# A change to a kernel

A Trainium2 kernel in raw Bass. Each change is traced through the code before it is run; then its result is given, and at the end why.

## The inputs

From the reference program:

~~~python
kernel_name = 'mk_xattn_ffn_d2_seqx_r4_1a9d7b'
~~~

The reference program's inputs, by name, type and shape:

~~~text
x: float32 [4, 512, 512]
ctx_1024: float32 [4, 512, 256]
L0_xattn_in_proj_w: float32 [512, 256]
L0_xattn_conv_w: float32 [512, 4]
L0_xattn_conv_b: float32 [512]
L0_xattn_x_proj_w: float32 [48, 512]
L0_xattn_dt_proj_w: float32 [512, 16]
L0_xattn_dt_proj_b: float32 [512]
L0_xattn_A_log: float32 [512, 16]
L0_xattn_D: float32 [512]
L0_ffn_gate_weight: float32 [64, 512]
L0_ffn_gate_up_proj: float32 [64, 384, 512]
L0_ffn_down_proj: float32 [64, 512, 192]
L0_ffn_similarity: float32 [64, 64]
L1_xattn_Wq: float32 [512, 2048]
L1_xattn_Wk: float32 [256, 2048]
L1_xattn_Wv: float32 [256, 2048]
L1_xattn_Wo: float32 [2048, 512]
L1_xattn_gq: float32 [128]
L1_xattn_gk: float32 [128]
L1_ffn_w1: float32 [2048, 512]
L1_ffn_w2: float32 [512, 2048]
~~~

## The kernel

This version passes the check below. Parts that the changes do not touch are left out, as marked.

~~~python
import concourse.bass as bass
from concourse import mybir
from contextlib import ExitStack
FP32 = mybir.dt.float32
F32R = mybir.dt.float32r
BF16 = mybir.dt.bfloat16
I32 = mybir.dt.int32
U32 = mybir.dt.uint32
ALU = mybir.AluOpType
ACT = mybir.ActivationFunctionType
AX = mybir.AxisListType
P = 128
BATCH, SEQ, DM = 4, 512, 512
ST = SEQ // P
NT = BATCH * ST
EPS = 1e-5
CD = 256
KC = CD // P
DI = 512
EC = DI // P
DS = 16
DR = 16
TAPS = 4
G = 2
NG = DS // G
NE, TOPK, SELK, THRESH = 64, 8, 4, 0.5
FI = 192
KD = DM // P
WS = 4
MAXT = BATCH * SEQ * TOPK // P + NE
MINT = BATCH * SEQ * TOPK // P
FILLS, FILL, FILL_Y = BATCH * NG // 2 - 1, 14, 5
# ... lines 33 to 39 stand in the diff
FN = DM * DF // P
MAGIC = 1.5 * 2.0 ** 23
QMAX = 127.0
def ds1(i):
    return bass.ds(i, 1)
def pool_waits(pool, c, sem, value):
    pool.wait_ge(sem, value).then_inc(c.pool_passed, 1)
def wait(eng, sem, value):
    if not isinstance(value, int) or value > 0:
        eng.wait_ge(sem, value)
def words(x):
    return x.bitcast(FP32)
def kv_step(s):
    return s // (ST * ST), s // ST % ST, s % ST
def kv_product(pe, out, m, s):
    b, t, hg = kv_step(s)
    n = 0
    for k in range(KC):
        for x, w in ((0, 0), (0, 1), (1, 0)):
            mm = pe.matmul(out, m.ctx_t[:, b, x, k, t * P:(t + 1) * P], m.w_kv[w][:, k, hg * DM:(hg + 1) * DM],
                           start=n == 0, stop=n == 3 * KC - 1)
            n += 1
# ... lines 62 to 67 stand in the diff
    def __init__(self, nc, ctx):
        self.nc, self.ctx = nc, ctx
    def sb(self, name, shape, dt=FP32):
        return self.ctx.enter_context(self.nc.sbuf_tensor(name, shape, dt))
    def ps(self, name, shape, dt=FP32):
        return self.ctx.enter_context(self.nc.psum_tensor(name, shape, dt))
    def sem(self, name):
        return self.nc.alloc_semaphore(name)
# ... lines 76 to 85 left out
def norm_statistics(nc, c, tag, loads=(), first=0):
    with ExitStack() as ctx:
# ... lines 88 to 98 left out
        def _(dve):
            with dve.Fori(first, NT) as t:
                dve.bn_stats(bn6[:, ds1(t), :].rearrange("p a b -> p (a b)"),
                             c.X[:, ds1(t), :].rearrange("p a b -> p (a b)")).then_inc(stats_made, 1)
            dve.wait_ge(stats_made, NT - first)
# ... lines 104 to 117 left out
def state_space(nc, c, m, d):
    with ExitStack() as ctx:
# ... lines 120 to 123 left out
        GROUPS = BATCH * STEPS // 2
# ... lines 125 to 173 left out
        def slot(x, n):
# ... lines 175 to 178 left out
        def _(sp):
# ... lines 180 to 213 left out
            for g in range(GROUPS):
# ... lines 215 to 223 left out
                for dram, skip, n in ((m.rows_dram, 0, FILLS * FILL), (m.y_dram, MINT, FILLS * FILL_Y)):
                    first, last = g * n // GROUPS, (g + 1) * n // GROUPS
# ... lines 226 to 230 left out
        def _(pe):
            def project(b, ec, out):
                pe.wait_ge(ctx_loaded[b % 2], b // 2 * 16 + 16)
                for k in range(KC):
                    mm = pe.matmul(out[:, :], w_in[:, k, ec * P:(ec + 1) * P], ctx_t[:, b % 2, k, :],
                                   start=k == 0, stop=k == KC - 1)
                mm.then_inc(x_made, 1)
            def convolve(ec, out):
                for k in range(TAPS):
                    mm = pe.matmul(out[:, :], conv_diag[:, ec * TAPS + k, :], x_pad[:, ec, k:k + SEQ],
                                   start=k == 0, stop=k == TAPS - 1)
                mm.then_inc(conv_done, 1)
            def project_u(b, out):
                pe.wait_ge(u_made, b * EC + EC)
                for ec in range(EC):
                    mm = pe.matmul(out[0:DR + 2 * DS, :], w_x[:, ec, :], u[:, b % 2, ec, :], start=ec == 0, stop=ec == EC - 1)
                mm.then_inc(dbc_made, 1)
# ... lines 248 to 275 left out
            def also(b, s):
# ... lines 277 to 357 left out
            for q in range(BATCH * STEPS):
# ... lines 359 to 367 left out
                for g in range(G):
                    mm = pe.matmul(ps_y[e][:, :], c.ident[:, :], c_state[:, q % 2, g, :], start=False, stop=False)
                mm.then_inc(product_used, 1)
# ... lines 371 to 373 left out
            last = BATCH * EC
            pe.wait_ge(x_added, last - 2)
# ... lines 376 to 378 left out
        def _(act):
# ... lines 380 to 433 left out
            def also(b, s):
# ... lines 435 to 499 left out
            last = BATCH * EC
# ... lines 501 to 503 left out
        def _(pool):
            def waits(sem, value):
                if value > 0:
                    pool_waits(pool, c, sem, value)
# ... lines 508 to 535 left out
        def _(dve):
# ... lines 537 to 566 left out
            def make_du(b, ec, out):
# ... lines 568 to 572 left out
                dve.tensor_tensor(out=slot(du, n), in0=out[:, :], in1=slot(u, n), op=ALU.mult).then_inc(du_made, 1)
# ... lines 574 to 599 left out
            def also(b, s):
                n, nb = b * EC, b + 1
                if b == 0 and s == 0:
                    dens(0, (2, 3))
                    boths((2, 3))
                if b == 0 and s == 1:
                    rests((2, 3))
                if b == 0 and s == 2:
                    deltas((2, 3))
                if b == 0 and s == 3:
                    dus((2, 3))
                if b and s == 0:
                    apply_gate(n - 2)
                    make_du(b, 3, bank[1])
                if b and s == 1:
                    apply_gate(n - 1)
                if s == PAIR - 1:
                    apply_gate(n)
                if s == PAIR:
                    apply_gate(n + 1)
                if nb == BATCH:
                    return
                if s == 26:
                    dens(nb, (0, 1))
                if s == 28:
                    make_du(nb, 0, bank[0])
                if s == 29:
                    make_du(nb, 1, bank[1])
                if s == 30:
                    dens(nb, (2, 3))
                if s == 31:
                    make_du(nb, 2, bank[0])
# ... lines 632 to 678 left out
def router_logits(nc, c, m, d):
    with ExitStack() as ctx:
# ... lines 681 to 691 left out
        flat = lambda x: x.rearrange("p k l -> p (k l)")
# ... lines 693 to 696 left out
        def _(pool):
            for i, (src, out, here) in enumerate(pieces):
                pool_waits(pool, c, kv_high, i + 1)
# ... lines 700 to 709 left out
        def _(pe):
            pe.wait_ge(m.gate_loaded, 16)
            for t in range(NT + 1):
# ... lines 713 to 720 left out
                if t >= 1:
# ... lines 722 to 725 left out
                    for k in range(KD):
                        mm = pe.matmul(ps_l[s % 2][:, :], xn_t[:, s % 2, k, :], w_gate[:, k, :],
                                       start=k == 0, stop=k == KD - 1)
                    mm.then_inc(logits_made, 1)
        @block.scalar
        def _(act):
            def high(src, out, here):
                act.wait_ge(here, 16)
                act.activation(out[0], src, ACT.Copy).then_inc(kv_high, 1)
# ... lines 735 to 744 left out
def route(nc, c, m, d):
    with ExitStack() as ctx:
# ... lines 747 to 752 left out
        before = p.sb("before", [P, P], BF16)
# ... lines 754 to 760 left out
        first = p.sb("first", [P, NT, NE], BF16)
        primary, second = p.sb("primary", [P, NT, NE], BF16), p.sb("second", [P, NT, NE], BF16)
# ... lines 763 to 792 left out
        def _(sp):
            sp.dma_start(m.raw_wk[:, :, :], d["w_k"].rearrange("(k p) n -> p k n", p=P)).then_inc(m.wk_here, 16)
            for s in range(KVS):
                b, t, hg = kv_step(s)
                sp.wait_ge(v_kept, s + 1)
                sp.dma_start(m.v_dram[b, t, hg, :, :], v_out[s % VB][:, :]).then_inc(v_stored[s % VB], 16)
# ... lines 799 to 801 left out
        def _(pool):
# ... lines 803 to 815 left out
            pool.wait_ge(m.sim_loaded, 16)
            pool.affine_select(out=m.sim[:, :], in_=m.sim[:, :], compare_op=ALU.not_equal, fill=1.0,
                               base=0, pattern=[[-1, NE]], channel_multiplier=1).then_inc(consts, 1)
# ... lines 819 to 825 stand in the diff
            act.activation(m.logits[:, :, :], m.logits[:, :, :], ACT.Exp).then_inc(exp_done, 1)
            for s in range(KVS):
                act.wait_ge(v_made, s + 1)
                if s >= VB:
                    act.wait_ge(v_stored[s % VB], 16 * (s // VB))
                act.activation(v_out[s % VB][:, :], ps_v[s % VB][:, :], ACT.Copy).then_inc(v_kept, 1)
        @block.vector
        def _(dve):
            n = [0]
            def link(ins):
                n[0] += 1
                ins.then_inc(dve_step, 1)
                dve.wait_ge(dve_step, n[0])
            def spread(x, last=NE):
                return x.rearrange("p (a b) -> p a b", b=1).broadcast_to([x.shape[0], x.shape[1], last])
            link(dve.tensor_reduce(most[:, :], m.logits[:, :, :], AX.X, ALU.max))
            dve.tensor_tensor(out=m.logits[:, :, :], in0=m.logits[:, :, :], in1=spread(most[:, :]),
                              op=ALU.subtract).then_inc(shifted, 1)
# ... lines 844 to 873 left out
            dve.sem_inc(chosen_made, 1)
# ... lines 875 to 905 left out
            dve.sem_inc(all_made, 1)
# ... lines 907 to 949 left out
        def _(pe):
# ... lines 951 to 957 left out
            for t in range(NT):
# ... lines 959 to 961 left out
                mm = pe.matmul(ps_sc[:, :], second[:, t, :], ones[:, 0:1], **st)
            mm.then_inc(counted, 1)
# ... lines 964 to 976 left out
            for h in range(2):
                mm = pe.matmul(ps_te[:, h * P:(h + 1) * P], te[:, h:h + 1], c.ident[:, :], start=True, stop=True)
            mm.then_inc(te_turned, 1)
            values(37, KVS)
def dispatch(nc, c, m, d):
    with ExitStack() as ctx:
        p = Pipe(nc, ctx)
        block = ctx.enter_context(nc.Block())
        KB = 8
        G4, NG4 = ST, BATCH
        raw = m.raw_wk
        g_q, g_k, gain = p.sb("g_q", [P, 1]), p.sb("g_k", [P, 1]), p.sb("gain", [P, 1])
        sq = p.sb("kv_sq", [P, G4, DM])
        ssum, rs = p.sb("kv_ssum", [P, 2, NH]), p.sb("kv_rs", [P, 2, NH])
        half, slope = p.sb("kv_half", [P, NH], I32), p.sb("kv_slope", [P, NH])
        k_n = p.sb("kv_kn", [P, G4, DM])
        k_out = p.sb("kv_k", [P, G4, DM])
# ... lines 994 to 996 left out
        k_made, k_squared, summed = p.sem("kv_k_made"), p.sem("kv_squared"), p.sem("kv_summed")
        k_summed = p.sem("kv_k_summed")
        rooted, k_normed = p.sem("kv_rooted"), p.sem("kv_k_normed")
# ... lines 1000 to 1010 stand in the diff
                    if g >= 1:
                        for s, n in steps(hg, g - 1):
                            second(hg, s, n)
        @block.sync
        def _(sp):
            with nc.allow_non_contiguous_dma(reason="one value a partition"):
                sp.dma_start(g_q[:, :], d["g_q"].rearrange("(p a) -> p a", a=1)).then_inc(gains, 16)
# ... lines 1018 to 1035 stand in the diff
            def product(hg, s, n):
                pe.wait_ge(k_kept, s + 1)
                pe.wait_ge(raw_low, hg + 1)
                b, t, i = n // ST, n % ST, 0
                for k in range(KC):
                    for x, w in ((0, 0), (0, 1), (1, 0)):
                        mm = pe.matmul(ps_k[n % KB][:, :], m.ctx_t[:, b, x, k, t * P:(t + 1) * P],
                                       m.w_kv[w][:, k, bass.ds(hg * DM, DM)], start=i == 0, stop=i == 3 * KC - 1)
                        i += 1
                mm.then_inc(k_made, 1)
            def turn(hg, s, n):
                pe.wait_ge(k_normed, s + 1)
                for h in range(ST):
                    tr = pe.transpose(ps_k[n % KB][:, h * P:(h + 1) * P], k_n[:, n % G4, h * P:(h + 1) * P],
# ... lines 1050 to 1053 left out
        def _(act):
            act.sem_inc(k_kept, KB)
            act.sem_inc(k_summed, G4 // 2)
            def square(hg, s, n):
                act.wait_ge(k_made, s + 1)
                if n % 2 == 0:
                    act.wait_ge(summed, hg * (NT // 2) + n // 2 + 1)
                    act.activation(sq[:, n % G4, :], ps_k[n % KB][:, :], ACT.Square).then_inc(k_squared, 1)
                    return
                act.wait_ge(k_summed, hg * (NT // 2) + n // 2 + 1)
                for h in range(ST):
                    i = n % G4 * ST + h
                    a = act.activation(sq[:, n % G4, h * HD:(h + 1) * HD], ps_k[n % KB][:, h * HD:(h + 1) * HD],
                                       ACT.Square, accum_out=ssum[:, n // G4 % 2, i:i + 1])
                a.then_inc(k_summed, 1)
            def keep(hg, s, n):
# ... lines 1070 to 1084 stand in the diff
                x, y = ssum[:, g % 2, :], rs[:, g % 2, :]
                done = [0]
                def link(ins):
                    done[0] += 1
                    ins.then_inc(rooted, 1)
                    dve.wait_ge(rooted, (hg * NG4 + g) * ROOT_STEPS + done[0])
                link(dve.tensor_scalar(out=x, in0=x, scalar1=HD * EPS, scalar2=None, op0=ALU.add))
# ... lines 1092 to 1102 left out
            for hg in range(ST):
                of = slice(hg * DM, (hg + 1) * DM)
                dve.wait_ge(raw_high, hg + 1)
                dve.tensor_tensor(out=m.w_kv[1][:, :, of], in0=raw[:, :, of], in1=m.w_kv[0][:, :, of],
                                  op=ALU.subtract).then_inc(raw_low, 1)
            dve.wait_ge(gains, 32)
            dve.scalar_tensor_tensor(out=gain[:, :], in0=g_q[:, :], scalar=HD ** 0.5, in1=g_k[:, :],
                                     op0=ALU.mult, op1=ALU.mult).then_inc(gain_made, 1)
            with dve.Fori(0, ST) as hg:
                for g in range(NG4):
                    for n in range(g * G4, (g + 1) * G4, 2):
                        dve.wait_ge(k_squared, hg * (NT // 2) + n // 2 + 1)
                        dve.tensor_reduce(ssum[:, g % 2, n % G4 * ST:(n % G4 + 1) * ST], by_head(sq[:, n % G4, :]),
                                          AX.X, ALU.add).then_inc(summed, 1)
                    dve.wait_ge(summed, (hg * NG4 + g + 2) * (G4 // 2))
                    dve.wait_ge(k_summed, (hg * NG4 + g + 2) * (G4 // 2))
                    root(hg, g)
                    for s, n in steps(hg, g):
                        dve.wait_ge(k_turned, s + 1)
                        dve.tensor_tensor(out=by_head(k_n[:, n % G4, :]), in0=by_head(ps_k[n % KB][:, :]),
# ... lines 1123 to 1141 stand in the diff
        ps_h = [p.ps(f"ps_h{i}", [FI // 2, 2 * P]) for i in range(2)]
# ... lines 1143 to 1155 stand in the diff
        part, sums, totals = p.sb("ff_part", [P, 2 * NC]), p.sb("ff_sums", [P, 2]), p.sb("ff_totals", [P, 2])
        every, scale = p.sb("ff_every", [P, 2 * P]), p.sb("ff_scale", [P, 2])
        ff_loaded = [p.sem(f"ff_loaded{i}") for i in range(RS)]
# ... lines 1159 to 1163 left out
        def ff_chunk(n):
            i, k = n // NC % 2, n % NC
# ... lines 1166 to 1170 left out
        rows_turned = p.sem("rows_turned")
        rows_high, rows_low = p.sem("rows_high"), p.sem("rows_low")
        gu_made = p.sem("gu_made")
# ... lines 1174 to 1180 stand in the diff
            return eng.value_load(m.table[0:1, T_PAIRS:T_PAIRS + 1], min_val=NE // 2, max_val=MAXT // 2)
        @block.gpsimd
        def _(pool):
            def load_raw(e, slot):
# ... lines 1185 to 1191 stand in the diff
                if not first:
# ... lines 1193 to 1256 stand in the diff
            def load(i, par):
                sp.dma_start(rows[par][:, :], m.rows_dram[bass.ds(i * P, P), :]).then_inc(rows_loaded[par], 16)
            sp.sem_inc(y_stored[0], 16)
            sp.sem_inc(y_stored[1], 16)
# ... lines 1261 to 1265 left out
            def store(i, par):
                sp.wait_ge(y_made, i + 3)
                sp.dma_start(m.y_dram[bass.ds(i * P, P), :], y[par][:, :]).then_inc(y_stored[par], 16)
# ... lines 1269 to 1277 left out
            for par in range(2):
                sp.wait_ge(y_stored[par], np * 16 + 16).then_inc(ended, 1)
                sp.wait_ge(rows_loaded[par], np * 16 + 16).then_inc(ended, 1)
        @block.tensor
        def _(pe):
            for s in (gu_made, hid_turned, out_made):
                pe.sem_inc(s, 2)
# ... lines 1285 to 1291 left out
            def gate_up(i, par, e, slot):
                pe.wait_ge(gu_ready, e + 1)
# ... lines 1294 to 1296 left out
                for k in range(KD):
                    for x, w in ((0, 0), (0, 1), (1, 0)):
                        mm = pe.matmul(ps_gu[par][:, :], rows_t[par][x][:, k, :],
                                       w_gu[w][:, ds1(slot), k, :].rearrange("p a f -> p (a f)"),
                                       start=n == 0, stop=n == 3 * KD - 1)
                        n += 1
                mm.then_inc(gu_made, 1)
            def turn_hidden(i, par):
                pe.wait_ge(hid_made, i + 3)
                pe.wait_ge(hid_t_made, i + 1)
                for k in range(2):
                    tr = pe.transpose(ps_h[par][:, k * P:(k + 1) * P],
                                      hid[par][:, k * FI // 2:(k + 1) * FI // 2], c.ident[:, :])
                tr.then_inc(hid_turned, 1)
            def down(i, par, e, slot):
# ... lines 1312 to 1321 stand in the diff
            gate_up(0, 0, 0, 0)
            turn_rows(1, 0, 1)
            with pe.Fori(0, np) as j:
                word = pe.value_load(m.table[0:1, ds1(j)], min_val=0, max_val=(1 << 3 * EB) - 1)
                of_tile = [word & (NE - 1), (word >> EB) & (NE - 1), word >> 2 * EB]
                slots = [e & (WS - 1) for e in of_tile]
# ... lines 1328 to 1333 left out
            turn_hidden(np * 2, 0)
        @block.scalar
        def _(act):
            act.sem_inc(rows_high, 2)
            def keep_rows(i, par):
                act.wait_ge(rows_turned, i + 1)
# ... lines 1340 to 1345 stand in the diff
                act.activation(silu_g[par][:, :], ps_gu[par][:, 0:FI], ACT.Silu).then_inc(silu_made, 1)
            def load_ff(n):
                if n >= 2 * NC + RS:
                    act.wait_ge(tern_made, n - 2 * NC - RS + 1)
# ... lines 1350 to 1352 left out
                to = raw_ff[:, n % RS, :]
                act.dma_start(to.rearrange("p (k n) -> p k n", k=parts) if parts else to, src)\
# ... lines 1355 to 1365 left out
            def store_ff(q):
                act.wait_ge(tern_made, q + 1)
                act.dma_start(c.ternary_dram[q // NC][:, q % NC * CH:(q % NC + 1) * CH], tern[:, q % 2, :])\
                    .then_inc(tern_stored[q % 2], 16)
            def ternary(j, par):
# ... lines 1371 to 1380 left out
                if j == NC + 5 and par == 0:
# ... lines 1382 to 1385 left out
                if q >= 1 and par == 1:
                    store_ff(q - 1)
                    if q - 1 + RS < 2 * NC:
                        load_ff(2 * NC + q - 1 + RS)
            np = pairs(act)
            keep_rows(0, 0)
            silu(0, 0)
            keep_rows(1, 1)
# ... lines 1394 to 1408 stand in the diff
        def _(dve):
            for s in (hid_made, hid_t_made, y_made, rows_low):
                dve.sem_inc(s, 2)
            def low_rows(i, par):
                dve.wait_ge(rows_high, i + 3)
                flat = lambda x: x[:, :, :].rearrange("p k l -> p (k l)")
                dve.tensor_tensor(out=flat(rows_t[par][1]), in0=ps_x[par][:, :], in1=flat(rows_t[par][0]),
                                  op=ALU.subtract).then_inc(rows_low, 1)
            def hidden(i, par):
                dve.wait_ge(silu_made, i + 1)
# ... lines 1419 to 1429 stand in the diff
                dve.tensor_copy(y[par][:, :], ps_o[par][:, :]).then_inc(y_made, 1)
            np = pairs(dve)
# ... lines 1432 to 1438 stand in the diff
                ins.then_inc(scale_step, 1)
                dve.wait_ge(scale_step, steps[0])
            def ternary(j, par):
                q = j - AHEAD + 2 * NC
                if j == NC + 3 and par == 0:
                    dve.wait_ge(abs_made, 2 * NC)
                    dve.tensor_reduce(sums[:, :], part[:, :].rearrange("p (i n) -> p i n", i=2), AX.X, ALU.add)\
                        .then_inc(sums_made, 1)
                if j == NC + 6 and par == 0:
# ... lines 1448 to 1452 left out
                    dve.sem_inc(scale_made, 1)
# ... lines 1454 to 1465 left out
            def both(j, also):
                for par in range(2):
                    i = j * 2 + par
# ... lines 1469 to 1475 stand in the diff
                both(j, True)
            with dve.Fori(AHEAD, np) as j:
                both(j, False)
def attention(nc, c, m, d):
    with ExitStack() as ctx:
        p = Pipe(nc, ctx)
        block = ctx.enter_context(nc.Block())
        HG = 4
        U = 2 * HG
        NPP = BATCH * NH // U
        NU = BATCH * NH
        w_q = p.sb("w_q", [P, 2, 2, KD, HD], F32R)
        w_o = p.sb("w_o", [P, 2, HG, 2, DM], F32R)
# ... lines 1489 to 1508 left out
        f_arrived = [p.sem(f"f_arrived{i}") for i in range(2 * TOPK)]
# ... lines 1510 to 1517 left out
        ps_o, ps_y = p.ps("ps_o", [P, SEQ]), p.ps("ps_yo", [P, DM])
# ... lines 1519 to 1554 left out
        def _(sp):
# ... lines 1556 to 1560 left out
            def load_kv(u):
                b, h = u // NH, u % NH
                wait(sp, k_low, u - 1)
                hg, n = h // ST, h % ST * HD
                sp.dma_start(raw_k[:, u % 2, :].rearrange("p (t l) -> p t l", t=ST),
                             m.k_dram[b, :, hg, :, n:n + HD].rearrange("t p l -> p t l")).then_inc(kv_loaded[u % 2], 16)
                wait(sp, v_low, u - 1)
                sp.dma_start(raw_v[:, u % 2, :].rearrange("p (t l) -> p t l", t=ST),
                             m.v_dram[b, :, hg, :, n:n + HD].rearrange("t p l -> p t l")).then_inc(kv_loaded[u % 2], 16)
# ... lines 1570 to 1585 left out
        def _(pe):
            def product(out, terms):
                n = 3 * len(terms)
                i = 0
                for lhs, rhs in terms:
                    for a, b in ((0, 0), (0, 1), (1, 0)):
                        mm = pe.matmul(out, lhs[a], rhs[b], start=i == 0, stop=i == n - 1)
# ... lines 1593 to 1598 left out
            def q_product(pp, k):
# ... lines 1600 to 1604 left out
                product(ps_q[:, :], [((w_q[:, par, 0, i, :], w_q[:, par, 1, i, :]), (moving(b, 0, i), moving(b, 1, i)))
                                     for i in range(KD)]).then_inc(q_made, 1)
            def q_sums(pp, k):
# ... lines 1608 to 1610 left out
                for t in range(ST):
                    mm = pe.matmul(ps_b[:, t:t + 1], q_sq[:, t * P:(t + 1) * P], ones[:, 0:1], start=True, stop=True)
                mm.then_inc(qsum_made, 1)
# ... lines 1614 to 1700 left out
        def _(act):
            def copy(out, in_, sem, **kw):
                act.activation(out, in_, ACT.Copy, **kw).then_inc(sem, 1)
# ... lines 1704 to 1747 left out
            def token_part(pp, k):
                tok = token_tile(pp * U + k, 2)
                if tok:
                    act.wait_ge(t_turned, tok[0] + 1)
                    b = tok[1] // ST
                    wait(act, q_made, NH * (b - 1))
# ... lines 1754 to 1782 left out
        def _(pool):
            def waits(sem, value):
                pool_waits(pool, c, sem, value)
# ... lines 1786 to 1863 left out
        def _(dve):
# ... lines 1865 to 1961 left out
            def prologue(dve):
                def combine(t):
                    for k in range(TOPK):
                        n = t * TOPK + k
                        dve.wait_ge(f_arrived[t % 2 * TOPK + k], 16 * (t // 2 + 1))
# ... lines 1967 to 1970 left out
                    dve.wait_ge(f_added, (t + 1) * TOPK)
# ... lines 1972 to 2032 left out
def feed_forward(nc, c, m, out):
    with ExitStack() as ctx:
# ... lines 2035 to 2044 left out
        ps_h = [p.ps(f"ps_fh{i}", [P, SEQ]) for i in range(4)]
# ... lines 2046 to 2069 left out
        def _(pe):
# ... lines 2071 to 2076 left out
            def up(t, par):
                pe.wait_ge(xq_kept, t + 1)
                for n in range(4):
                    wait(pe, gelu_made, t * 4 + n - 3)
                    for k in range(KD):
                        mm = pe.matmul(ps_h[n][:, :], xq_t[par][:, k, :], m.w1q[:, k, n * SEQ:(n + 1) * SEQ],
                                       start=k == 0, stop=k == KD - 1)
                    mm.then_inc(h_made, 1)
# ... lines 2085 to 2092 left out
            def down(t, par):
# ... lines 2094 to 2096 left out
                for k in range(KF):
                    if k % 8 == 0:
                        pe.wait_ge(hq_kept, t * 2 + k // 8 + 1)
                    mm = pe.matmul(ps_y[:, :], hq_t[:, k, :], m.w2q[:, k, :], start=k == 0, stop=k == KF - 1)
                mm.then_inc(y_made, 1)
# ... lines 2102 to 2105 left out
        def _(act):
# ... lines 2107 to 2118 left out
            def behind(t, par):
                wait(act, y_made, t)
                for i in range(2):
                    act.wait_ge(hq_turned, t * 2 + i + 1)
                    act.activation(hq_t[:, i * 8:(i + 1) * 8, :].rearrange("p k l -> p (k l)"), ps_t[i][:, :],
                                   ACT.Copy).then_inc(hq_kept, 1)
# ... lines 2125 to 2130 left out
        def _(pool):
            def part(t, par):
                pool_waits(pool, c, h_clipped, t + 1)
                if t >= 2:
                    pool_waits(pool, c, hq_turned, (t - 1) * 2)
                pool.tensor_scalar(out=hq[par][:, 0:DF // 2], in0=hf[par][:, 0:DF // 2], scalar1=-MAGIC, scalar2=1.0,
                                   op0=ALU.add, op1=ALU.mult).then_inc(hq_made, 1)
                pool_waits(pool, c, h_half_clipped, t + 1)
# ... lines 2139 to 2142 left out
        def _(dve):
            def link(t, n, ins):
                ins.then_inc(step, 1)
# ... lines 2146 to 2167 left out
            def hidden_scales(t, par):
# ... lines 2169 to 2171 left out
                dve.sem_inc(h_scaled, 1)
# ... lines 2173 to 2192 left out
def program(nc, d, out, stages=STAGES):
    with ExitStack() as ctx:
# ... lines 2195 to 2213 left out
        if stages >= 2:
# ... lines 2215 to 2225 left out
            with nc.cleanup_on_exit():
                with ExitStack() as first:
# ... lines 2228 to 2232 left out
                    m.ctx_t = q.sb("kv_ctx", [P, BATCH, 2, KC, SEQ], F32R)
                    m.w_kv = [q.sb(f"kv_w{i}", [P, KC, NH * HD], F32R) for i in range(2)]
                    with ExitStack() as raws:
                        q = Pipe(nc, raws)
                        m.raw_wv = q.sb("raw_wv", [P, KC, NH * HD])
                        m.raw_ctx = q.sb("raw_ctx", [P, BATCH, KC * SEQ])
                        m.wv_here, m.ctx_here = q.sem("wv_here"), q.sem("ctx_here")
                        m.w_gate, m.gate_loaded = q.sb("w_gate", [P, KD, NE]), q.sem("gate_loaded")
                        norm_statistics(nc, c, "n1", [
                            (m.w_gate[:, :, :], d["gate_w"].rearrange("(k p) e -> p k e", p=P), m.gate_loaded),
                            (m.sim[:, :], d["similarity"], m.sim_loaded),
                            (m.raw_wv[:, :, :], d["w_v"].rearrange("(k p) n -> p k n", p=P), m.wv_here),
                            (m.raw_ctx[:, :, :].rearrange("p b (k l) -> p (b k) l", k=KC),
# ... lines 2246 to 2252 stand in the diff
        if stages >= 3:
            with nc.cleanup_on_exit():
                attention(nc, c, m, d)
            moe.close()
        if stages >= 4:
            m.w1q = p.sb("w1q", [P, KD, DF], BF16)
# ... lines 2259 to 2262 left out
            norm_statistics(nc, c, "n3", loads, first=(BATCH - 1) * ST)
# ... lines 2264 to 2300 left out
~~~

## The check

Each version is built for the chip and then run in the instruction-level simulator with its race detector on. The run must end, and the outputs must be finite and agree with the reference within bounds. A version can fail by a data race, a semaphore race, a deadlock, NaN or inf, wrong values, a read of memory that it has not written, or a refusal by the build. The simulator fills memory that was never written with NaN and refuses most reads of bytes that still belong to an earlier tile. The race detector takes semaphore waits and drains, with what follows from them, as order. Queue order serves between TensorE's matmuls and transposes, except in the row-tile case below; on another engine it does not order a compute instruction's write after an earlier compute instruction's read, whatever the distance. It also counts as data races, when nothing orders them, two engines on one PSUM bank and 32-partition quadrant, reads included; two matmuls from different row tiles of one tiling mode into one bank and quadrant; and two Pool instructions in which different Q7 cores both read or both write the same 16 partitions, the cores being counted from each operand's start partition. A wait on an engine's compute instruction covers its earlier compute instructions. Most reads of SBUF or PSUM bytes last written under another tensor's name are refused, padding included.

## Change 1, to the kernel above

~~~diff
--- before.py
+++ after.py
@@ -33,7 +33,7 @@
 T_END, T_PAIRS = P, P + NE
 EB = (NE - 1).bit_length()
 NH, HD = 16, 128
-EARLY = 26
+EARLY, FLYING = 26, 2
 KVS = BATCH * (SEQ // P) * (NH * HD // DM)
 DF = 2048
 KF = DF // P
@@ -62,6 +62,7 @@
     return mm
 def send(pool, m, n):
     k, t = n // NT, n % NT
+    wait(pool, m.sent[n % FLYING], 16 * (n // FLYING))
     return pool.indirect_dma_start(m.rows_dram, bass.IndirectOffsetOnAxis(ap=m.pos[:, k, t:t + 1], axis=0),
                                    m.xn[:, t, :], None)
 class Pipe:
@@ -819,7 +820,7 @@
             for n in range(EARLY):
                 if n % NT == 0:
                     pool_waits(pool, c, pos_made, n // NT + 1)
-                send(pool, m, n).then_inc(m.sent, 16)
+                send(pool, m, n).then_inc(m.sent[n % FLYING], 16)
         @block.scalar
         def _(act):
             act.wait_ge(shifted, 1)
@@ -1000,11 +1001,20 @@
         k_turned, k_kept = p.sem("kv_k_turned"), p.sem("kv_k_kept")
         k_stored = [p.sem(f"kv_k_stored{i}") for i in range(G4)]
         ROOT_STEPS = 12
+        raw_w = p.sb("raw_aw", [P, 2, 2, DM])
+        out_w = p.sb("out_aw", [P, 2, 2, 2, DM], F32R)
+        aw_loaded = [p.sem("aw_loaded0"), p.sem("aw_loaded1")]
+        aw_stored = [p.sem("aw_stored0"), p.sem("aw_stored1")]
+        aw_high, aw_low = p.sem("aw_high"), p.sem("aw_low")
+        def pair_no(hg, r):
+            return hg * ST + r
         def steps(hg, g):
             return [(hg * NT + g * G4 + t, g * G4 + t) for t in range(G4)]
-        def rolled(eng, first, second):
+        def rolled(eng, first, second, also=None):
             with eng.Fori(0, ST) as hg:
                 for g in range(NG4 + 1):
+                    if also and g >= 1:
+                        also(hg, g - 1)
                     if g < NG4:
                         for s, n in steps(hg, g):
                             first(hg, s, n)
@@ -1018,18 +1028,47 @@
                 sp.dma_start(g_k[:, :], d["g_k"].rearrange("(p a) -> p a", a=1)).then_inc(gains, 16)
             for i in range(G4):
                 sp.sem_inc(k_stored[i], 16)
+            for i in range(2):
+                sp.sem_inc(aw_stored[i], 32)
+            def load_heads(hg, r):
+                sp.wait_ge(aw_low, pair_no(hg, r) + 1)
+                for h in range(2):
+                    head, to = hg * ST + r % 2 * 2 + h, raw_w[:, r % 2, h, :]
+                    if r < 2:
+                        ins = sp.dma_start(to.rearrange("p (k n) -> p k n", k=KD),
+                                           d["w_q"][bass.ds(head, 1), :, :].rearrange("a p (k n) -> (a p) k n", k=KD))
+                    else:
+                        ins = sp.dma_start(to, d["w_o"][bass.ds(head * HD, HD), :])
+                    ins.then_inc(aw_loaded[r % 2], 16)
+            def store_heads(hg, r):
+                sp.wait_ge(aw_low, pair_no(hg, r) + 3)
+                for h in range(2):
+                    head = bass.ds(hg * ST + r % 2 * 2 + h, 1)
+                    to = (m.wq_dram[head, :, :, :, :].rearrange("a p x k n -> (a p) (x k n)") if r < 2 else
+                          m.wo_dram[head, :, :, :].rearrange("a p x n -> (a p) (x n)"))
+                    sp.dma_start(to, words(out_w[:, r % 2, h, :, :].rearrange("p x n -> p (x n)")))\
+                        .then_inc(aw_stored[r % 2], 16)
             with sp.Fori(0, ST) as hg:
                 for n in range(NT):
+                    if n % G4 == 0:
+                        load_heads(hg, n // G4)
+                    if n in (8, 12):
+                        store_heads(hg, (n - 8) // G4)
                     sp.wait_ge(k_kept, hg * NT + n + 1 + KB)
                     sp.dma_start(m.k_dram[n // ST, n % ST, ds1(hg), :, :].rearrange("a p l -> (a p) l"),
                                  k_out[:, n % G4, :]).then_inc(k_stored[n % G4], 16)
+                store_heads(hg, 2)
+                store_heads(hg, 3)
             for i in range(G4):
                 sp.wait_ge(k_stored[i], 16 * KVS // G4 + 16)
+            for i in range(2):
+                sp.wait_ge(aw_stored[i], 32 * ST * 2 + 32)
         @block.gpsimd
         def _(pool):
             for n in range(EARLY, NT * TOPK):
-                send(pool, m, n).then_inc(m.sent, 16)
-            pool.wait_ge(m.sent, 16 * NT * TOPK)
+                send(pool, m, n).then_inc(m.sent[n % FLYING], 16)
+            for i in range(FLYING):
+                pool.wait_ge(m.sent[i], 16 * NT * TOPK // FLYING)
         @block.tensor
         def _(pe):
             pe.sem_inc(k_turned, G4)
@@ -1070,15 +1109,24 @@
                 act.wait_ge(k_turned, s + 1 + G4)
                 act.wait_ge(k_stored[n % G4], (hg * NG4 + n // G4) * 16 + 16)
                 act.activation(k_out[:, n % G4, :], ps_k[n % KB][:, :], ACT.Copy, scale=gain[:, 0:1]).then_inc(k_kept, 1)
+            def heads_high(hg, r):
+                act.wait_ge(aw_loaded[r % 2], hg * 64 + r // 2 * 32 + 32)
+                act.wait_ge(aw_stored[r % 2], hg * 64 + r // 2 * 32 + 32)
+                act.activation(out_w[:, r % 2, :, 0, :], raw_w[:, r % 2, :, :], ACT.Copy).then_inc(aw_high, 1)
             act.wait_ge(m.wk_here, 16)
             for hg in range(ST):
                 of = slice(hg * DM, (hg + 1) * DM)
                 act.activation(m.w_kv[0][:, :, of], raw[:, :, of], ACT.Copy).then_inc(raw_high, 1)
             act.wait_ge(gain_made, 1)
-            rolled(act, square, keep)
+            rolled(act, square, keep, heads_high)
         @block.vector
         def _(dve):
             dve.sem_inc(summed, G4 // 2)
+            dve.sem_inc(aw_low, 2)
+            def heads_low(hg, r):
+                dve.wait_ge(aw_high, pair_no(hg, r) + 1)
+                dve.tensor_tensor(out=out_w[:, r % 2, :, 1, :], in0=raw_w[:, r % 2, :, :], in1=out_w[:, r % 2, :, 0, :],
+                                  op=ALU.subtract).then_inc(aw_low, 1)
             def by_head(x):
                 return x.rearrange("p (h n) -> p h n", h=ST)
             def root(hg, g):
@@ -1123,19 +1171,22 @@
                                           in1=rs[:, g % 2, n % G4 * ST:(n % G4 + 1) * ST]
                                           .rearrange("p (h n) -> p h n", n=1).broadcast_to([P, ST, HD]),
                                           op=ALU.mult).then_inc(k_normed, 1)
+                    heads_low(hg, g)
 def experts(nc, c, m, d):
     with ExitStack() as ctx:
         p = Pipe(nc, ctx)
         block = ctx.enter_context(nc.Block())
         raw_gu = [p.sb(f"raw_gu{i}", [P, KD * 2 * FI]) for i in range(WS)]
         w_gu = p.sb("w_gu_high", [P, WS, KD, 2 * FI], F32R), p.sb("w_gu_low", [P, WS, KD, 2 * FI], F32R)
-        w_dn = p.sb("w_dn", [FI // 2, WS, 2, DM])
+        raw_dn = p.sb("raw_dn", [FI // 2, WS, 2 * DM])
+        w_dn = (p.sb("w_dn_high", [FI // 2, WS, 2, DM], F32R), p.sb("w_dn_low", [FI // 2, WS, 2, DM], F32R))
         rows = [p.sb(f"rows{i}", [P, DM]) for i in range(2)]
         rows_t = [(p.sb(f"rows_t_high{i}", [P, KD, P], F32R), p.sb(f"rows_t_low{i}", [P, KD, P], F32R))
                   for i in range(2)]
         silu_g = [p.sb(f"silu_g{i}", [P, FI]) for i in range(2)]
         hid = [p.sb(f"hid{i}", [P, FI]) for i in range(2)]
-        hid_t = [p.sb(f"hid_t{i}", [FI // 2, 2, P]) for i in range(2)]
+        hid_t = [(p.sb(f"hid_t_high{i}", [FI // 2, 2, P], F32R), p.sb(f"hid_t_low{i}", [FI // 2, 2, P], F32R))
+                 for i in range(2)]
         y = [p.sb(f"y{i}", [P, DM]) for i in range(2)]
         ps_x = [p.ps(f"ps_rx{i}", [P, KD * P]) for i in range(2)]
         ps_gu = [p.ps(f"ps_gu{i}", [P, 2 * FI]) for i in range(2)]
@@ -1143,13 +1194,11 @@
         ps_o = [p.ps(f"ps_o{i}", [P, DM]) for i in range(2)]
         raw_loaded = [p.sem(f"raw_gu_loaded{i}") for i in range(WS)]
         dn_loaded = [p.sem(f"dn_loaded{i}") for i in range(WS)]
-        gu_high, gu_ready, dn_ready = p.sem("gu_high"), p.sem("gu_ready"), p.sem("dn_ready")
+        gu_high, gu_ready = p.sem("gu_high"), p.sem("gu_ready")
+        dn_high, dn_ready = p.sem("dn_high"), p.sem("dn_ready")
         rows_loaded = [p.sem("rows_loaded0"), p.sem("rows_loaded1")]
         y_stored = [p.sem("y_stored0"), p.sem("y_stored1")]
         ended = p.sem("ended")
-        raw_w = p.sb("raw_aw", [P, 2, DM])
-        out_w = p.sb("out_aw", [P, 2, 2, DM], F32R)
-        aw_loaded, aw_high, aw_low, aw_stored = (p.sem(x) for x in ("aw_loaded", "aw_high", "aw_low", "aw_stored"))
         CH, RS, AHEAD = 1024, 4, NE // 2 - 1
         NC = FN // CH
         raw_ff, tern = p.sb("raw_ff", [P, RS, CH]), p.sb("tern", [P, 2, CH], BF16)
@@ -1174,7 +1223,7 @@
         silu_made = p.sem("silu_made")
         hid_made = p.sem("hid_made")
         hid_turned = p.sem("hid_turned")
-        hid_t_made = p.sem("hid_t_made")
+        hid_t_high, hid_t_made = p.sem("hid_t_high_made"), p.sem("hid_t_made")
         out_made = p.sem("out_made")
         y_made = p.sem("y_made")
         def pairs(eng):
@@ -1185,7 +1234,7 @@
                 pool.dma_start(raw_gu[slot][:, :], d["gate_up"][ds1(e), :, :].rearrange("a p f -> (a p) f"))\
                     .then_inc(raw_loaded[slot], 16)
             def load_down(e, slot):
-                pool.dma_start(w_dn[:, slot, :, :].rearrange("p k f -> p (k f)"),
+                pool.dma_start(raw_dn[:, slot, :],
                                d["down"][ds1(e), :, :].rearrange("a p f -> (a p) f")).then_inc(dn_loaded[slot], 16)
             def expert(e4, slot, first=False, last=False):
                 e = e4 * WS + slot
@@ -1193,64 +1242,33 @@
                     done = pool.value_load(m.table[0:1, bass.ds(e4 * WS + (T_END + slot - WS), 1)], min_val=1,
                                            max_val=MAXT)
                     pool_waits(pool, c, out_made, done + 2)
-                load_down(e, slot)
                 pool_waits(pool, c, raw_loaded[slot], e4 * 16 + 16)
                 flat = lambda w: w[:, slot, :, :].rearrange("p k f -> p (k f)")
                 pool.tensor_copy(flat(w_gu[0]), raw_gu[slot][:, :]).then_inc(gu_high, 1)
                 pool_waits(pool, c, gu_high, e + 1)
                 pool.tensor_tensor(out=flat(w_gu[1]), in0=raw_gu[slot][:, :], in1=flat(w_gu[0]),
                                    op=ALU.subtract).then_inc(gu_ready, 1)
+                pool_waits(pool, c, dn_loaded[slot], e4 * 16 + 16)
+                pool.tensor_copy(flat(w_dn[0]), raw_dn[:, slot, :]).then_inc(dn_high, 1)
                 if not last:
                     pool_waits(pool, c, gu_ready, e + 1)
                     load_raw(e + WS, slot)
-                pool.wait_ge(dn_loaded[slot], e4 * 16 + 16).then_inc(dn_ready, 1)
-            def load_heads(kind, j):
-                if kind == "w_q":
-                    for h in range(2):
-                        pool.dma_start(raw_w[:, h, :].rearrange("p (k n) -> p k n", k=KD),
-                                       d["w_q"][bass.ds(j * 2 + h, 1), :, :].rearrange("a p (k n) -> (a p) k n", k=KD))\
-                            .then_inc(aw_loaded, 16)
-                else:
-                    for h in range(2):
-                        pool.dma_start(raw_w[:, h, :], d["w_o"][bass.ds((j * 2 + h) * HD, HD), :]).then_inc(aw_loaded, 16)
-            def split_heads(kind, j, n, following):
-                pool_waits(pool, c, aw_loaded, n * 32 + 32)
-                if not (isinstance(n, int) and n == 0):
-                    pool_waits(pool, c, aw_stored, n * 32)
-                pool.tensor_copy(out_w[:, :, 0, :], raw_w[:, :, :]).then_inc(aw_high, 1)
-                pool_waits(pool, c, aw_high, n + 1)
-                pool.tensor_tensor(out=out_w[:, :, 1, :], in0=raw_w[:, :, :], in1=out_w[:, :, 0, :],
-                                   op=ALU.subtract).then_inc(aw_low, 1)
-                pool_waits(pool, c, aw_low, n + 1)
-                if following:
-                    load_heads(*following)
-                for h in range(2):
-                    to = (m.wq_dram[bass.ds(j * 2 + h, 1), :, :, :, :].rearrange("a p x k n -> (a p) (x k n)")
-                          if kind == "w_q" else
-                          m.wo_dram[bass.ds(j * 2 + h, 1), :, :, :].rearrange("a p x n -> (a p) (x n)"))
-                    pool.dma_start(to, words(out_w[:, h, :, :].rearrange("p x n -> p (x n)"))).then_inc(aw_stored, 16)
-            J = NE // WS // 2
-            load_heads("w_q", 0)
+                pool_waits(pool, c, dn_high, e + 1)
+                pool.tensor_tensor(out=flat(w_dn[1]), in0=raw_dn[:, slot, :], in1=flat(w_dn[0]),
+                                   op=ALU.subtract).then_inc(dn_ready, 1)
+                if not last:
+                    pool_waits(pool, c, dn_ready, e + 1)
+                    load_down(e + WS, slot)
             for slot in range(WS):
                 load_raw(slot, slot)
+                load_down(slot, slot)
             for slot in range(WS):
                 expert(0, slot, first=True)
-            split_heads("w_q", 0, 0, ("w_q", 1))
-            with pool.Fori(1, J - 1) as e4:
+            with pool.Fori(1, NE // WS - 1) as e4:
                 for slot in range(WS):
                     expert(e4, slot)
-                split_heads("w_q", e4, e4, ("w_q", e4 + 1))
             for slot in range(WS):
-                expert(J - 1, slot)
-            split_heads("w_q", J - 1, J - 1, ("w_o", 0))
-            with pool.Fori(J, 2 * J - 1) as e4:
-                for slot in range(WS):
-                    expert(e4, slot)
-                split_heads("w_o", e4 - J, e4, ("w_o", e4 - J + 1))
-            for slot in range(WS):
-                expert(2 * J - 1, slot, last=True)
-            split_heads("w_o", J - 1, 2 * J - 1, None)
-            pool.wait_ge(aw_stored, 32 * 2 * J)
+                expert(NE // WS - 1, slot, last=True)
         @block.sync
         def _(sp):
             np = pairs(sp)
@@ -1312,10 +1330,13 @@
                 pe.wait_ge(dn_ready, e + 1)
                 pe.wait_ge(hid_t_made, i + 3)
                 pe.wait_ge(y_made, i + 1)
+                n = 0
                 for k in range(2):
-                    mm = pe.matmul(ps_o[par][:, :], hid_t[par][:, k, :],
-                                   w_dn[:, ds1(slot), k, :].rearrange("p a f -> p (a f)"),
-                                   start=k == 0, stop=k == 1)
+                    for x, w in ((0, 0), (0, 1), (1, 0)):
+                        mm = pe.matmul(ps_o[par][:, :], hid_t[par][x][:, k, :],
+                                       w_dn[w][:, ds1(slot), k, :].rearrange("p a f -> p (a f)"),
+                                       start=n == 0, stop=n == 5)
+                        n += 1
                 mm.then_inc(out_made, 1)
             np = pairs(pe)
             turn_rows(0, 0, 0)
@@ -1340,6 +1361,11 @@
                 act.wait_ge(gu_made, i + 1)
                 act.activation(rows_t[par][0][:, :, :].rearrange("p k l -> p (k l)"), ps_x[par][:, :],
                                ACT.Copy).then_inc(rows_high, 1)
+            def high_hidden(i, par):
+                act.wait_ge(hid_turned, i + 3)
+                act.wait_ge(out_made, i + 1)
+                act.activation(hid_t[par][0][:, :, :].rearrange("p k l -> p (k l)"), ps_h[par][:, :],
+                               ACT.Copy).then_inc(hid_t_high, 1)
             def silu(i, par):
                 act.wait_ge(gu_made, i + 3)
                 act.wait_ge(hid_made, i + 1)
@@ -1394,15 +1420,17 @@
             def both(j, also):
                 for par in range(2):
                     i = j * 2 + par
+                    high_hidden(i, par)
                     silu(i + 1, 1 - par)
                     keep_rows(i + 2, par)
                     if also:
                         ternary(j, par)
             for j in range(AHEAD):
                 both(j, True)
-            store_ff(2 * NC - 1)
             with act.Fori(AHEAD, np) as j:
                 both(j, False)
+            high_hidden(np * 2, 0)
+            store_ff(2 * NC - 1)
             for i in range(2):
                 act.wait_ge(tern_stored[i], NC * 16)
         @block.vector
@@ -1419,11 +1447,12 @@
                 dve.wait_ge(hid_turned, i + 1)
                 dve.tensor_tensor(out=hid[par][:, :], in0=silu_g[par][:, :], in1=ps_gu[par][:, FI:2 * FI],
                                   op=ALU.mult).then_inc(hid_made, 1)
-            def keep_hidden(i, par):
-                dve.wait_ge(hid_turned, i + 3)
+            def low_hidden(i, par):
+                dve.wait_ge(hid_t_high, i + 1)
                 dve.wait_ge(out_made, i + 1)
-                dve.tensor_copy(hid_t[par][:, :, :].rearrange("p k l -> p (k l)"), ps_h[par][:, :])\
-                    .then_inc(hid_t_made, 1)
+                flat = lambda x: x[:, :, :].rearrange("p k l -> p (k l)")
+                dve.tensor_tensor(out=flat(hid_t[par][1]), in0=ps_h[par][:, :], in1=flat(hid_t[par][0]),
+                                  op=ALU.subtract).then_inc(hid_t_made, 1)
             def keep_out(i, j, par):
                 dve.wait_ge(out_made, i + 3)
                 dve.wait_ge(y_stored[par], j * 16 + 16)
@@ -1432,7 +1461,7 @@
             low_rows(0, 0)
             hidden(0, 0)
             low_rows(1, 1)
-            keep_hidden(0, 0)
+            low_hidden(0, 0)
             steps = [0]
             def link(ins):
                 steps[0] += 1
@@ -1469,7 +1498,7 @@
                     hidden(i + 1, 1 - par)
                     low_rows(i + 2, par)
                     keep_out(i, j, par)
-                    keep_hidden(i + 1, 1 - par)
+                    low_hidden(i + 1, 1 - par)
                     if also:
                         ternary(j, par)
             for j in range(AHEAD):
@@ -2246,7 +2275,7 @@
                              d["ctx_t"].rearrange("(b k p) l -> p (b k) l", p=P, k=KC), m.ctx_here)])
                         router_logits(nc, c, m, d)
                     q = Pipe(nc, first)
-                    m.raw_wk, m.wk_here, m.sent = q.sb("raw_wk", [P, KC, NH * HD]), q.sem("wk_here"), q.sem("sent")
+                    m.raw_wk, m.wk_here, m.sent = q.sb("raw_wk", [P, KC, NH * HD]), q.sem("wk_here"), [q.sem(f"sent{i}") for i in range(FLYING)]
                     route(nc, c, m, d)
                     dispatch(nc, c, m, d)
                 experts(nc, c, m, d)
~~~

### Trace

1. The diff in order.
 - `FLYING = 2`; `send` first waits on `m.sent[n % FLYING]`, and `m.sent` becomes a list of two semaphores.
 - `dispatch`: new `raw_aw` (8 KiB a partition), `out_aw` (16 KiB), six new semaphores, and an `also` hook in `rolled`. SP gets `load_heads` and `store_heads`, ScalarE `heads_high`, VectorE `heads_low`.
 - `experts`: `raw_dn` plus split `w_dn` and `hid_t`; the head work leaves Pool; Pool splits the down weights; PE `down` has six matmuls; ScalarE gets `high_hidden`; VectorE's `keep_hidden` becomes `low_hidden`; `store_ff(2 * NC - 1)` moves behind the loop.

2. Sends. NT*TOPK = 128.
 - n=0 and 1 wait for nothing; n=2 waits `sent[0] >= 16`; n=26 in `dispatch` waits `sent[0] >= 208`, the 13 even sends 0..24; n=127 waits `sent[1] >= 1008`.
 - Each semaphore has one DMA in flight, so no count is filled by another DMA.
 - The closing waits ask 16*128//2 = 1024 each, and 64 sends each give exactly that.

3. Head loads. Can a load overwrite `raw_w` while it is read? Let p = hg*4 + r.
 - `aw_low` starts at 2, and the low part of pair q brings it to q+3. Load p waits p+1, that is pair p-2, the last user of slot r%2.
 - That subtract itself waited for `aw_high`, so the ScalarE read is over too. p=0 and 1 are met by the initial 2; p=15 waits 16, met by pair 13.

4. `out_w` and the shared counts. Use u of a slot is hg*2 + r//2.
 - `aw_loaded` wait: 32u+32, both DMAs of that use. The next pair of loads comes only after the low part, so no later DMA can fill the count.
 - `aw_stored` wait: 32u+32, which is the initial 32 plus u complete uses. Stores of use u come after this wait.
 - Final: 32*4*2+32 = 288, equal to 32 + 8*32.
 - `store_heads` waits p+3, exactly the low part of p, and through `aw_high` the high part.

5. Head addresses. `head = hg*ST + r%2*2 + h` gives 0,1 and 2,3 for `w_q` in r=0,1, the same for `w_o` in r=2,3, and 12..15 at hg=3. All 16 heads of both are stored once. The views are [P, 512] on loads and [P, 1024] on stores, fp32 words on both sides, so SP makes no cast. The per-slot `out_w` view [P, 2, 512] matches `raw_w`.

6. Could SP, ScalarE and VectorE block one another in `dispatch`?
 - ScalarE: square g0; high 0, square g1, keep g0; high 1, square g2, keep g1; high 2, square g3, keep g2; high 3, keep g3.
 - High 1 needs the load at SP n=4, which needs `k_kept` through n=3: keep g0, already issued. High 2 needs the n=8 load and, with it, store 0; high 3 needs the n=12 load and store 1. Both follow keeps already issued.
 - VectorE runs low g after its norm of group g. High g needs only keep g-1, hence norm g-1, which precedes low g-1.
 - At the next hg, load 0 comes after stores 2 and 3, whose low parts need high 2 and 3 of the earlier trip. No cycle forms.

7. Pool, down weights.
 - Slot 0 of e4=0: the prologue loaded `raw_dn`; wait 16, copy high, wait `dn_high >= 1`, subtract into low, `dn_ready` 1, wait, then load e=4 into the same raw slot.
 - e4=14 loads up to e=63; e4=15 loads nothing more.
 - May the split overwrite weights still in use? The wait `out_made, done + 2` stands before both copies, and `done` is the tile end of expert e-WS.
 - PE waits `dn_ready >= e+1`, now completed by the subtract, with the high part before it. All operands start at partition 0 in SBUF, so the core split agrees.

8. Hidden tiles. `hid_turned`, `hid_t_made` and `out_made` start at 2; `hid_t_high` at 0.
 - `high_hidden(i)` waits turn i (i+3) and down i-2 (`out_made >= i+1`). `low_hidden(i)` waits `hid_t_high >= i+1`, so the two reads of the `ps_h[par]` bank are ordered.
 - `turn_hidden(i)` waits `hid_t_made >= i+1`, low i-2, so PE does not touch the bank during either read.
 - `down(i)` waits i+3. Its six matmuls start at n=0 and stop at n=5, with K=96 and N=512, one bank. VectorE has only one PSUM input, within the rule of the Trainium skill's PSUM page.

9. Counts at the ends. ScalarE does high i in `both`, from high 0 on, and high 2np last. VectorE does low 0 in the prologue and low i+1 in `both`, ending at 2np with par 0. Both make 2np+1. The last turn, `turn_hidden(np * 2, 0)`, supplies it.

10. New dependence of VectorE on ScalarE: can ternary work lock it?
 - VectorE's `ternary(j, par)` now stands behind `low_hidden(2j+par+1)`, which needs ScalarE's high 2j+par+1, issued after ScalarE's `ternary(j, par)`.
 - ScalarE's `store_ff(q-1)` at (j, 1) waits `tern_made >= q`, made in VectorE's trip j-1, behind low 2j at the latest. High 2j was issued at (j, 0).
 - The last store needs `tern_made >= 16`, made at trip 30, possibly behind low 62. High 62 is the first act of the dynamic loop. In its old place the store would have preceded it; the new place, after the loop, removes that cycle. For the last store, `tern_stored` is awaited only afterwards.
 - Most of ScalarE's other ternary waits are in lines left out. The visible milestones, NC+3 against NC+5 and NC+6=14 against the first q at j=15, leave a trip or more.

11. Prologue and middle trip. `low_hidden(0)` needs high 0, which needs turn 0, `hidden(0)` and `silu(0)`, all issued earlier. Middle: high i precedes `silu(i+1)`; turn i needs `hidden(i)`, whose silu came a trip earlier. `down(i)` needs low i, behind `keep_out(i-1)`, which needs down i-1. The PE loop body is partly left out, but the diff does not alter it.

12. Space. `experts` holds about 24 raw_gu, 48 w_gu, 48 down, 12 rows, 3 silu and hid, 4 hid_t, 4 y, 20 ternary and 1 more: 164 KiB, growth 22 KiB. With X at 32 it is about 196 KiB plus small tensors; whether `m.xn` is closed by then is not printed. `dispatch` grows 24 KiB. No exact total can be formed.

13. Weighing. No printed line leaves an access unordered or a count short. The riskiest new access is `low_hidden` reading `ps_h` after ScalarE, closed by `dve.wait_ge(hid_t_high, i + 1)`; the riskiest order is the last ternary store, closed by its move. What remains is space and the hidden ternary waits. The forecast is a pass.

Verdict before the run: it passes the check (chance of passing: 82 in 100).

### Result

The version passed the check. It also gave the right result on a Trainium2 chip.

## Why change 1 passed

A near version deadlocked:

~~~text
DeadlockException: Deadlock detected!
simulate(): machine quiescent with 5 timeline(s) still parked — deadlock:
  Core 0: DVE waits for ACT, ACT waits for DVE.
  The program has branches, so an instruction said to be still to come may never run.
  Core 0: DVE is stuck at I-9616 (EventSemaphore, just before kernel.py:1454): hid_t_high_made (Sem199) is 62 and must be >= 63. ACT I-8789 (Activation, kernel.py:1367) would add 1, but comes 5 instructions after I-8775, where ACT is stuck; 2 more instructions would add to it.
[cut]
~~~

From that version to this one:

~~~diff
--- before.py
+++ after.py
@@ -1428,8 +1428,8 @@
             for j in range(AHEAD):
                 both(j, True)
-            store_ff(2 * NC - 1)
             with act.Fori(AHEAD, np) as j:
                 both(j, False)
             high_hidden(np * 2, 0)
+            store_ff(2 * NC - 1)
             for i in range(2):
                 act.wait_ge(tern_stored[i], NC * 16)
~~~

The easiest place to break is where VectorE's ternary work meets ScalarE's stores. In trip `j`, `par` 1, VectorE runs `low_hidden(i + 1, 1 - par)` before `ternary(j, par)`. `low_hidden` now has `dve.wait_ge(hid_t_high, i + 1)`, so ternary work can stand behind ScalarE's `high_hidden`.

`AHEAD` is 31 and `NC` is 8. In the last unrolled trip, j=30, VectorE calls `low_hidden(62)`, which waits for `hid_t_high` 63. The unrolled ScalarE trips issue `high_hidden(0)` to `high_hidden(61)`, which is 62 increments. The 63rd is the first call in `act.Fori(AHEAD, np)`.

The near version had `store_ff(2 * NC - 1)`, with its wait for `tern_made` 16, before that loop. Its message gives the same numbers: `hid_t_high_made` is 62 and must be >= 63, with ScalarE stuck five instructions before the Activation that would add 1. The printed part of the message does not name ScalarE's semaphore; it is likely `tern_made`, because the store's position is the only difference.

Here the store stands after the loop and `high_hidden(np * 2, 0)`. `high_hidden(62)` can therefore run, VectorE passes to its last ternary part, and the store follows. The rule comes from the code and the message: each engine stops at its first unmet wait, so increments placed behind it cannot arrive.

The trace in hindsight. The forecast was right. Step 10 decided it: it found `low_hidden(62)`, `tern_made >= 16` and the moved store, and the near run's 62 against 63 confirms its count.

Step 11 is false in "whose silu came a trip earlier": `silu(i)` is issued in the preceding `par` step, which for odd `i` lies in the same trip `j`. The order it needed still holds.

Step 10's "`tern_stored` is awaited only afterwards" rests partly on left-out lines, as do its remaining ternary waits and the PE loop body in step 11. The pass settles those doubts for the tested run, and the open space total of step 12. Step 10's "possibly behind low 62" is likely settled too: VectorE stopped exactly there while ScalarE was stuck.

To carry over. When a change makes one engine's side work wait on a second engine, check at the boundary between unrolled trips and the dynamic loop that the second engine issues the needed increment before it waits for that side work's result.
